# A change to a kernel

A Trainium2 kernel in raw Bass. Each change is traced through the code before it is run; then its result is given, and at the end why.

## The inputs

From the reference program:

~~~python
kernel_name = 'mk_flamingo_gated_d1_seqx_r2_9a1a53'
~~~

The reference program's inputs, by name, type and shape:

~~~text
x: float32 [8, 512, 512]
ctx_1024: float32 [8, 512, 512]
g_xattn: float32 [1]
g_ffn: float32 [1]
L0_xattn_w_sim: float32 [1536]
L0_xattn_b_sim: float32 [1]
L0_xattn_W_qv: float32 [2048, 512]
L0_xattn_b_qv: float32 [512]
L0_ffn_Wq: float32 [512, 512]
L0_ffn_Wk: float32 [512, 512]
L0_ffn_Ws: float32 [512, 40]
L0_ffn_Wd: float32 [512, 40]
L0_ffn_Wv: float32 [5, 512, 64]
L0_ffn_Wo: float32 [5, 64, 512]
~~~

## The kernel

This version passes the check below. Parts that the changes do not touch are left out, as marked.

~~~python
from contextlib import ExitStack
from dataclasses import dataclass
import concourse.bass as bass
from concourse import mybir
F32 = mybir.dt.float32
F32R = mybir.dt.float32r
I32 = mybir.dt.int32
BF16 = mybir.dt.bfloat16
ALU = mybir.AluOpType
ACT = mybir.ActivationFunctionType
AX_X = mybir.AxisListType.X
P = 128
EPS = 1e-5
PASSES = ((0, 0), (0, 1), (1, 0))
def mean_rstd(dve, part, stats, size, mean, work, rstd, done, count):
    both, diff, var, guess = work[:, 0:2], work[:, 2], work[:, 3], work[:, 4]
    def written(n):
        dve.wait_ge(done, count + n)
    if part == 0:
        by_kind = stats.rearrange("p t k -> p k t")
        dve.tensor_tensor(both, by_kind[:, 1:3], by_kind[:, 4:6], ALU.add).then_inc(done, 1)
        dve.tensor_tensor(diff, by_kind[:, 1], by_kind[:, 4], ALU.subtract).then_inc(done, 1)
# ... lines 23 to 45 left out
ROOT_PARTS = 14
ROOT_STEPS = 17
@dataclass
class Both:
    ident: object
    x1_norm: object
    x1_stats: object
# ... lines 53 to 75 left out
def cross_attention(nc, block, both, x, ctx, ctx_t, g_xattn, w_sim, w_sim_cols, b_sim, w_qv, b_qv, x1, w_vsd, wq, wk):
    B, T, D = x.shape
    NT, ND = T // P, D // P
    assert NT == ND == 4
    with ExitStack() as mem:
        def sb(name, shape, dt=F32):
            return mem.enter_context(nc.sbuf_tensor(name, shape, dt))
        def sem(name):
            return mem.enter_context(nc.semaphore(name))
        ident, x1_norm, x1_stats = both.ident, both.x1_norm, both.x1_stats
        stage, spare, x_sb, tmp = both.stage, both.spare, both.x_sb, both.tmp
        ones = sb("ones", [P, P])
# ... lines 88 to 126 left out
        ps_f = mem.enter_context(nc.psum_tensor("ps_f", [P, 2, D], F32))
        ps_s = mem.enter_context(nc.psum_tensor("ps_s", [P, 2, T], F32))
        ps_h = mem.enter_context(nc.psum_tensor("ps_h", [P, 2, T], F32))
        ps_t = mem.enter_context(nc.psum_tensor("ps_t", [P, 4, P], F32))
        ps_b = mem.enter_context(nc.psum_tensor("ps_b", [P, T], F32))
        cols_loaded = sem("cols_loaded")
        dots_loaded = sem("dots_loaded")
# ... lines 134 to 159 left out
        ew1_biased = sem("ew1_biased")
# ... lines 161 to 193 left out
        def of(dram, b):
            return dram[bass.ds(b, 1)].rearrange("o p t d -> (o p) t d")
        def cast_hi(act, pair, k, operand):
            return act.activation(pair[:, 0, k, :], operand[:, k, :], ACT.Copy)
        def take_lo(eng, pair, k, operand):
            return eng.tensor_tensor(pair[:, 1, k, :], operand[:, k, :], pair[:, 0, k, :].bitcast(F32), ALU.subtract)
        def stage_loaded(eng, b, t, use):
            eng.wait_ge(slot_loaded[t], b * (3 * 16) + use * 16 - 16)
        def first_x_loaded(eng, t):
            eng.wait_ge(slot_loaded[t], 16)
        def ctx_source(eng, b, t, first):
            if first:
                eng.wait_ge(c0_loaded[t], 16)
                return weh_raw
            stage_loaded(eng, b, t, 2)
            return stage
        def ctx_t_source(eng, b, k, first):
            if first:
                eng.wait_ge(ct0_loaded[k], 16)
                return x_sb
            stage_loaded(eng, b, k, 1)
            return stage
        e_sb = stage
        wh_raw, weh_raw = we_raw, wc_raw
        @block.sync
        def _(sp):
            def load_x(b, first=False, second=False):
                for t in range(NT):
                    if second:
                        sp.wait_ge(et_ps, t + 1)
                    elif not first:
                        sp.wait_ge(c_lo, b * NT - NT + t + 1)
                    sp.dma_start(stage[:, t, :], of(x_dram, b)[:, t, :]).then_inc(slot_loaded[t], 16)
            def load_ctx_t(b):
                for k in range(ND):
                    sp.wait_ge(et_ps, b * NT + k + 1)
                    sp.wait_ge(ew1_ready, b * NT + k + 1)
                    sp.dma_start(stage[:, k, :], of(ct_dram, b)[:, k, :]).then_inc(slot_loaded[k], 16)
            def load_ctx(b):
                for t in range(NT):
                    sp.wait_ge(ct_lo, b * ND + t + 1)
                    sp.dma_start(stage[:, t, :], of(c_dram, b)[:, t, :]).then_inc(slot_loaded[t], 16)
            def load_first_ctx_t():
                for k in range(ND):
                    sp.dma_start(x_sb[:, k, :], of(ct_dram, 0)[:, k, :]).then_inc(ct0_loaded[k], 16)
            def load_first_ctx():
                for t in range(NT):
                    sp.dma_start(weh_raw[:, t, :], of(c_dram, 0)[:, t, :]).then_inc(c0_loaded[t], 16)
            def load_residual(b):
                sp.dma_start(x_sb[:], of(x_dram, b)).then_inc(res_loaded, 16)
            def store(b, t):
                sp.wait_ge(x1_ready, b * NT + t + 1)
                sp.dma_start(of(x1_dram, b)[:, t, :], x_sb[:, t, :]).then_inc(x1_stored, 16)
            def next_loads(b, more):
                load_ctx_t(b + 1)
                load_ctx(b + 1)
                for t in range(NT - 2):
                    store(b, t)
                if more:
                    load_x(b + 2)
                for t in range(NT - 2, NT):
                    store(b, t)
                sp.wait_ge(x1_stored, (b + 1) * NT * 16)
                sp.wait_ge(x1_stats_done, (b + 1) * NT)
                load_residual(b + 1)
            load_x(0, True)
            sp.dma_start(w_cols[:], w_sim_cols).then_inc(cols_loaded, 16)
            load_first_ctx_t()
            sp.dma_start(w1_row[:], w_sim[0:D].partition_broadcast(P)).then_inc(dots_loaded, 16)
            sp.dma_start(bsim_col[:], b_sim.partition_broadcast(P)).then_inc(dots_loaded, 16)
            load_first_ctx()
            sp.dma_start(gate_raw[:], g_xattn.partition_broadcast(P)).then_inc(bias_loaded, 16)
            sp.dma_start(bias_row[:], b_qv.partition_broadcast(P)).then_inc(bias_loaded, 16)
            sp.dma_start(wh_raw[:], w_blocks[1]).then_inc(wh_loaded, 16)
            load_x(1, second=True)
            sp.wait_ge(c_lo, NT)
            sp.dma_start(weh_raw[:], w_blocks[2]).then_inc(weh_loaded, 16)
            sp.wait_ge(ct_lo, ND)
            load_residual(0)
            sp.wait_ge(w_lo, ND)
            sp.dma_start(we_raw[:], w_blocks[0]).then_inc(wraw_loaded, 16)
            sp.wait_ge(w_lo, 2 * ND)
            sp.dma_start(wc_raw[:], w_blocks[3]).then_inc(wraw_loaded, 16)
            with sp.Fori(0, B - 2) as b:
                next_loads(b, True)
            next_loads(B - 2, False)
            sp.wait_ge(c_lo, B * NT)
            sp.dma_start(stage[:], of(x1_dram, 0)).then_inc(ahead_loaded, 16)
            sp.wait_ge(wec_ready, B * ND)
            sp.dma_start(we_raw[:, :, 0:w_vsd.shape[1]], w_vsd.rearrange("(k p) n -> p k n", p=P)).then_inc(both.wx_loaded, 16)
            sp.dma_start(wc_raw[:], wq.rearrange("(k p) n -> p k n", p=P)).then_inc(both.wq_loaded, 16)
            sp.wait_ge(wec_lo, B * ND)
            sp.dma_start(tmp[:], wk.rearrange("(k p) n -> p k n", p=P)).then_inc(both.wk_loaded, 16)
            for t in range(NT):
                store(B - 1, t)
        @block.gpsimd
        def _(pool):
            pool.memset(ident[:], 0.0).then_inc(ident_ready, 1)
            pool.memset(ones[:], 1.0).then_inc(ident_ready, 1)
            pool.wait_ge(ident_ready, 2)
            pool.affine_select(out=ident[:], in_=ident[:], compare_op=ALU.not_equal, fill=1.0, base=0,
                               pattern=[[-1, P]], channel_multiplier=1).then_inc(ident_ready, 1)
            def ctx_lo(b, first=False):
                for t in range(NT):
                    pool.wait_ge(c_hi, b * NT + t + 1)
                    take_lo(pool, c_2, t, weh_raw if first else stage).then_inc(c_lo, 1)
            def weight_lo(pair, raw, before, tiles):
                for k in tiles:
                    pool.wait_ge(w_hi, before + k + 1)
                    take_lo(pool, pair, k, raw).then_inc(w_lo, 1)
            def row_lo(b, k):
                pool.wait_ge(et_hi, b * ND + k + 1)
                take_lo(pool, e_t2, k, e_t).then_inc(et_lo, 1)
            def rows_lo(b):
                for k in range(ND):
                    row_lo(b, k)
            def scaled_lo(b, k):
                pool.wait_ge(eh_hi, b * ND + k + 1)
                take_lo(pool, eh_t2, k, tmp).then_inc(eh_lo, 1)
            def rest(b):
                for k in range(ND):
                    scaled_lo(b, k)
                    if k:
                        add_bias(b, k - 1)
            def add_bias(b, t):
                if t == 0:
                    pool.wait_ge(bias_ready, 1)
                    pool.wait_ge(res_loaded, b * 16 + 16)
                pool.tensor_tensor(x_sb[:, t, :], x_sb[:, t, :], bias_row[:], ALU.add).then_inc(xb_ready, 1)
            pool.wait_ge(es_lo, NT - 1)
            ctx_lo(0, True)
            pool.wait_ge(newton, 2 * ROOT_STEPS)
            weight_lo(wh, wh_raw, 0, range(ND))
            weight_lo(weh, weh_raw, ND, range(ND))
            for k in range(ND):
                scaled_lo(0, k)
                row_lo(0, k)
            pool.wait_ge(wec_ready, ND)
            add_bias(0, 0)
            add_bias(0, 1)
            add_bias(0, 2)
            ctx_lo(1)
            add_bias(0, NT - 1)
            rows_lo(1)
            with pool.Fori(0, B - 2) as b:
                rest(b + 1)
                ctx_lo(b + 2)
                add_bias(b + 1, NT - 1)
                rows_lo(b + 2)
            rest(B - 1)
            add_bias(B - 1, NT - 1)
            for k in range(ND):
                pool.wait_ge(both.wq_hi, k + 1)
                take_lo(pool, c_t2, k, wc_raw).then_inc(both.wq_lo, 1)
        def turned_e(t):
            return ps_s[:, 0, :].rearrange("p (k t) -> p k t", k=ND) if t % 2 else ps_t[:]
        first_turned = [ps_t[:]] + [bank.rearrange("p (k t) -> p k t", k=ND)
                                    for bank in (ps_f[:, 0, :], ps_f[:, 1, :], ps_h[:, 0, :])]
        turned_y = [ps_h[:, 0, :], ps_s[:, 0, :], ps_s[:, 1, :], ps_t[:].rearrange("p k t -> p (k t)")]
        @block.scalar
        def _(act):
            def copy_e(b, t, first=False):
                act.wait_ge(et_ps, b * NT + t + 1)
                act.activation(e_t[:, :, t * P:(t + 1) * P], first_turned[t] if first else turned_e(t),
                               ACT.Copy).then_inc(et_copied, 1)
            def first_scaled_hi(t):
                cols = slice(t * P, (t + 1) * P)
                act.wait_ge(es_ready, t + 1)
                act.activation(es_t2[:, 0, :, cols], tmp[:, :, cols], ACT.Copy).then_inc(es_hi, 1)
            def ctx_t_hi(b, k, first):
                cast_hi(act, c_t2, k, ctx_t_source(act, b, k, first)).then_inc(ct_hi, 1)
            def scaled_e_hi(b, k):
                act.wait_ge(es_ready, b * ND + k + 1)
                act.activation(es_t2[:, 0, k, :], tmp[:, k, :], ACT.Copy).then_inc(es_hi, 1)
            def ctx_hi(b, first, tiles=range(NT)):
                for t in tiles:
                    cast_hi(act, c_2, t, ctx_source(act, b, t, first)).then_inc(c_hi, 1)
            def weights_hi(pair, raw, loaded, tiles):
                act.wait_ge(loaded, 16)
                for k in tiles:
                    cast_hi(act, pair, k, raw).then_inc(w_hi, 1)
            def rows_hi(b, tiles):
                for k in tiles:
                    act.activation(e_t2[:, 0, k, :], e_t[:, k, :], ACT.Copy).then_inc(et_hi, 1)
            def softmax_exp(b, t):
                act.wait_ge(nmax_ready, b * NT + t + 1)
                if t >= 2:
                    act.wait_ge(at_ps, b * NT + t - 1)
                act.activation(a_sb[:, t % 2, :], ps_s[:, t % 2, :], ACT.Exp, bias=nmax[:, t:t + 1],
                               accum_out=den[:, t:t + 1]).then_inc(a_exp, 1)
            def probs_hi(b, t):
                act.wait_ge(at_ps, b * NT + t + 1)
                act.activation(a_t2[:, 0, :, t * P:(t + 1) * P], ps_t[:], ACT.Copy).then_inc(at_hi, 1)
            def normalise(b, t):
                act.wait_ge(rden_ready, b * NT + t + 1)
                act.activation(a_sb[:, t % 2, :], a_sb[:, t % 2, :], ACT.Copy, scale=rden[:, t:t + 1]).then_inc(a_ready, 1)
            def softmax(b):
                for t in range(NT + 1):
                    if t < NT:
                        softmax_exp(b, t)
                    if t:
                        probs_hi(b, t - 1)
            def attended(b, first, more):
                if not first:
                    act.wait_ge(feat_ps, b * NT)
                    rows_hi(b, range(ND))
                for k in range(ND):
                    act.wait_ge(ht_ps, b * ND + k + 1)
                    act.activation(h_t2[:, 0, k, :], ps_h[:, k % 2, :], ACT.Copy).then_inc(ht_hi, 1)
                    if k == int(first):
                        act.wait_ge(b_dve, b * 6 + 4)
                        act.activation(bexp[:], mtot[:], ACT.Exp, bias=ngmax[:, 0:1],
                                       accum_out=bsum[:, 0:1]).then_inc(bexp_ready, 1)
                    act.wait_ge(eh_ready, b * ND + k + 1)
                    act.activation(eh_t2[:, 0, k, :], tmp[:, k, :], ACT.Copy).then_inc(eh_hi, 1)
                for k in range(ND):
                    act.wait_ge(wec_ready, b * ND + k + 1)
                    act.activation(wec[:, 0, k, :], tmp[:, k, :], ACT.Copy).then_inc(wec_hi, 1)
                    if more and k in (1, 2):
                        if k == 1:
                            act.wait_ge(hc_ready, b * ND + ND)
                            act.wait_ge(et_lo, b * ND + ND)
                        copy_e(b + 1, k - 1)
            def front(b):
                for t in range(2, NT):
                    copy_e(b, t)
                for k in range(ND):
                    ctx_t_hi(b, k, False)
                    scaled_e_hi(b, k)
                ctx_hi(b, False)
            def first_softmax():
                for k in range(ND):
                    ctx_t_hi(0, k, True)
                first_scaled_hi(0)
                copy_e(0, 0, True)
                ctx_hi(0, True, (0, 1))
                first_scaled_hi(1)
                copy_e(0, 1, True)
                softmax_exp(0, 0)
                first_scaled_hi(2)
                normalise(0, 0)
                copy_e(0, 2, True)
                softmax_exp(0, 1)
                probs_hi(0, 0)
                first_scaled_hi(3)
                normalise(0, 1)
                copy_e(0, 3, True)
                probs_hi(0, 1)
                softmax_exp(0, 2)
                normalise(0, 2)
                ctx_hi(0, True, (2, 3))
                probs_hi(0, 2)
                softmax_exp(0, 3)
                normalise(0, 3)
                probs_hi(0, 3)
                weights_hi(wh, wh_raw, wh_loaded, range(ND))
                rows_hi(0, range(ND))
                act.wait_ge(bias_loaded, 2 * 16)
                act.activation(gate[:], gate_raw[:], ACT.Tanh).then_inc(gate_ready, 1)
                act.wait_ge(gate_ready, 1)
                act.activation(bias_row[:], bias_row[:], ACT.Copy, scale=gate[:, 0:1]).then_inc(bias_ready, 1)
                weights_hi(weh, weh_raw, weh_loaded, range(ND))
            first_softmax()
            attended(0, True, True)
            with act.Fori(0, B - 2) as b:
                front(b + 1)
                softmax(b + 1)
                attended(b + 1, False, True)
            front(B - 1)
            softmax(B - 1)
            attended(B - 1, False, False)
            act.wait_ge(ahead_loaded, 16)
# ... lines 466 to 482 left out
        def _(dve):
            def row_stats(b, t, first=False):
                if first:
                    first_x_loaded(dve, t)
                else:
                    stage_loaded(dve, b, t, 0)
                dve.bn_stats(stats[:, t, :], stage[:, t, :]).then_inc(stats_done, 1)
            def root(b, part):
                if part == 0:
                    dve.wait_ge(stats_done, b * NT + NT)
                mean_rstd(dve, part, stats[:], D, mean[:], work[:], rstd[:], newton, b * ROOT_STEPS)
            def normalise_x(b, t):
                if t == 0:
                    dve.wait_ge(newton, b * ROOT_STEPS + ROOT_STEPS)
                dve.tensor_scalar(e_sb[:, t, :], e_sb[:, t, :], mean[:, t:t + 1], rstd[:, t:t + 1],
                                  ALU.subtract, ALU.mult).then_inc(e_ready, 1)
            def row_dot(b, t):
                dve.wait_ge(e_ready, b * NT + t + 1)
                if t >= 2:
                    dve.wait_ge(ew1_ready, b * NT + t - 1)
                dve.tensor_tensor_reduce(out=junk[:, t % 2, :], in0=e_sb[:, t, :], in1=w1_row[:], scale=1.0,
                                         scalar=0.0, op0=ALU.mult, op1=ALU.add,
                                         accum_out=ew1[:, t:t + 1]).then_inc(ew1_ready, 1)
            def ctx_t_lo(b, k, first):
                dve.wait_ge(ct_hi, b * ND + k + 1)
                take_lo(dve, c_t2, k, x_sb if first else stage).then_inc(ct_lo, 1)
            def scaled_e(b, k):
                dve.wait_ge(wec_lo, b * ND - ND + k + 1)
                dve.tensor_scalar(tmp[:, k, :], e_t[:, k, :], w3_col[:, k:k + 1], w2_col[:, k:k + 1],
                                  ALU.mult, ALU.add).then_inc(es_ready, 1)
            def scaled_e_lo(b, k):
                dve.wait_ge(es_hi, b * ND + k + 1)
                take_lo(dve, es_t2, k, tmp).then_inc(es_lo, 1)
            def first_scaled(t):
                dve.wait_ge(et_ps, t + 1)
                if t == 0:
                    dve.wait_ge(cols_loaded, 16)
                for k in range(ND):
                    last = dve.tensor_scalar(tmp[:, k, t * P:(t + 1) * P], first_turned[t][:, k, :], w3_col[:, k:k + 1],
                                             w2_col[:, k:k + 1], ALU.mult, ALU.add)
                last.then_inc(es_ready, 1)
            def first_scaled_lo(t):
                cols = slice(t * P, (t + 1) * P)
                dve.wait_ge(es_ready, t + 1)
                dve.wait_ge(es_hi, t + 1)
                dve.tensor_tensor(es_t2[:, 1, :, cols], tmp[:, :, cols], es_t2[:, 0, :, cols].bitcast(F32),
                                  ALU.subtract).then_inc(es_lo, 1)
            def row_dots(b):
                for t in range(NT):
                    row_dot(b, t)
                bias_dots(b)
            def first_dots():
                dve.wait_ge(ew1_ready, NT)
                dve.wait_ge(dots_loaded, 2 * 16)
                dve.tensor_scalar(ew1[:], ps_b[:, 0:NT], bsim_col[:, 0:1], None, ALU.add).then_inc(ew1_biased, 1)
            def bias_dots(b):
                dve.wait_ge(ew1_ready, b * NT + NT)
                dve.tensor_scalar(ew1[:], ew1[:], bsim_col[:, 0:1], None, ALU.add).then_inc(ew1_biased, 1)
# ... lines 541 to 554 left out
            def row_max(b, t):
                dve.wait_ge(s_ready, b * NT + t + 1)
                dve.tensor_reduce(nmax[:, t:t + 1], ps_s[:, t % 2, :], AX_X, ALU.max, negate=True).then_inc(
                    nmax_ready, 1)
            def invert(b, t):
                dve.wait_ge(a_exp, b * NT + t + 1)
                dve.reciprocal(rden[:, t:t + 1], den[:, t:t + 1]).then_inc(rden_ready, 1)
            def normalise(b, t):
                invert(b, t)
                dve.wait_ge(rden_ready, b * NT + t + 1)
                dve.tensor_scalar(a_sb[:, t % 2, :], a_sb[:, t % 2, :], rden[:, t:t + 1], None,
                                  ALU.mult).then_inc(a_ready, 1)
            def probs_lo(b, t):
                dve.wait_ge(at_hi, b * NT + t + 1)
                dve.tensor_tensor(a_t2[:, 1, :, t * P:(t + 1) * P], ps_t[:],
                                  a_t2[:, 0, :, t * P:(t + 1) * P].bitcast(F32), ALU.subtract).then_inc(at_lo, 1)
            def row_totals(b):
                dve.wait_ge(nmax_ready, b * NT + NT)
                dve.wait_ge(ew1_biased, b + 1)
                dve.scalar_tensor_tensor(mtot[:], nmax[:], -1.0, ew1[:], ALU.mult, ALU.add).then_inc(b_dve, 1)
            def row_totals_max(b):
                dve.wait_ge(b_dve, b * 6 + 1)
                dve.reduce_max(pmax[:], mtot[:], AX_X).then_inc(b_dve, 1)
# ... lines 578 to 610 left out
                    root(1, part)
                probs_lo(0, 3)
                first_dots()
                row_totals(0)
                row_totals_max(0)
                for part in range(5, ROOT_PARTS):
                    root(1, part)
            def softmax(b, more):
                stats_after = {0: (0, 1), 1: (2, 3)}
                root_after = {2: range(7), 3: range(7, ROOT_PARTS)}
                row_max(b, 0)
                row_max(b, 1)
                for t in range(NT):
                    normalise(b, t)
                    if 2 <= t + 1 < NT:
                        row_max(b, t + 1)
                    if t == NT - 1:
                        row_totals(b)
                    if more:
                        for t_next in stats_after.get(t, ()):
                            row_stats(b + 1, t_next)
                        for part in root_after.get(t, ()):
                            root(b + 1, part)
                    probs_lo(b, t)
                    if t == 0:
                        residual(b - 1, 2)
                    if t == 1:
                        x1_row_stats(b - 1, 2)
                row_totals_max(b)
            def row_share(b, k):
                dve.tensor_tensor_reduce(out=junk[:, k % 2, :], in0=e_t[:, k, :], in1=ps_b[:], scale=1.0, scalar=0.0,
                                         op0=ALU.mult, op1=ALU.add, accum_out=hc[:, k:k + 1]).then_inc(hc_ready, 1)
            def attended(b, first, more):
                dve.wait_ge(b_pe, b * 4 + 1)
                dve.tensor_reduce(gmax[:], ps_b[0:1, 0:P], AX_X, ALU.max, negate=True).then_inc(b_dve, 1)
                if not first:
                    residual(b - 1, NT - 1)
                    x1_row_stats(b - 1, NT - 1)
                late = int(first)
                for k in range(ND):
                    if k == late:
                        dve.wait_ge(b_pe, b * 4 + 2)
                        dve.tensor_copy(ngmax[:], ps_b[:, 0:1]).then_inc(b_dve, 1)
                    elif k == 1 + late:
                        dve.wait_ge(b_pe, b * 4 + 3)
                        dve.reciprocal(rtot[:], ps_b[:, 0:1]).then_inc(b_dve, 1)
                        dve.wait_ge(b_dve, b * 6 + 5)
                        dve.tensor_scalar(batt[:], bexp[:], rtot[:, 0:1], None, ALU.mult).then_inc(b_dve, 1)
                    dve.wait_ge(ht_hi, b * ND + k + 1)
                    dve.tensor_tensor(h_t2[:, 1, k, :], ps_h[:, k % 2, :], h_t2[:, 0, k, :].bitcast(F32),
                                      ALU.subtract).then_inc(ht_lo, 1)
                    dve.tensor_tensor(tmp[:, k, :], ps_h[:, k % 2, :], e_t[:, k, :], ALU.mult).then_inc(eh_ready, 1)
                    if more and k < ND - 1:
                        normalise_x(b + 1, k)
                    if k == ND - 2 + late:
                        dve.wait_ge(b_pe, b * 4 + 4)
                        row_share(b, 0)
                for k in range(1, ND):
                    if k >= 2:
                        dve.wait_ge(hc_ready, b * ND + k - 1)
                    row_share(b, k)
                if more:
                    normalise_x(b + 1, ND - 1)
                dve.wait_ge(wraw_loaded, 2 * 16)
                for k in range(ND + 1):
                    if k < ND:
                        dve.wait_ge(hc_ready, b * ND + k + 1)
                        dve.wait_ge(eh_lo, b * ND + k + 1)
                        dve.scalar_tensor_tensor(tmp[:, k, :], wc_raw[:, k, :], hc[:, k:k + 1], we_raw[:, k, :],
                                                 ALU.mult, ALU.add).then_inc(wec_ready, 1)
                    if k:
                        dve.wait_ge(wec_hi, b * ND + k)
                        take_lo(dve, wec, k - 1, tmp).then_inc(wec_lo, 1)
                if not first:
                    keep_stats(b - 1)
                    dve.wait_ge(all_stats_done, b)
            def residual(b, t):
                dve.wait_ge(xb_ready, b * NT + t + 1)
                dve.wait_ge(feat_ps, b * NT + t + 1)
                dve.scalar_tensor_tensor(x_sb[:, t, :], ps_f[:, t % 2, :], gate[:, 0:1], x_sb[:, t, :],
                                         ALU.mult, ALU.add).then_inc(x1_ready, 1)
            def x1_row_stats(b, t):
                dve.wait_ge(x1_ready, b * NT + t + 1)
                dve.bn_stats(x1_stats[:, t, :], x_sb[:, t, :]).then_inc(x1_stats_done, 1)
            def keep_stats(b):
                dve.wait_ge(x1_stats_done, b * NT + NT)
                dve.tensor_scalar(all_stats[:, bass.ds(b * NT, NT), :], x1_stats[:], 1.0, None,
                                  ALU.mult).then_inc(all_stats_done, 1)
            for t in range(NT):
                row_stats(0, t, True)
            for part in range(ROOT_PARTS):
                root(0, part)
            first_softmax()
            attended(0, True, True)
            with dve.Fori(0, B - 2) as b:
                front(b + 1)
                softmax(b + 1, True)
                attended(b + 1, False, True)
            front(B - 1)
            softmax(B - 1, False)
            attended(B - 1, False, False)
            before = slice(0, (B - 1) * NT)
            for part in range(ROOT_PARTS):
                mean_rstd(dve, part, all_stats[:], D, all_mean[:], all_work[:], x1_norm[:, 0, before], x1_newton, 0)
            dve.wait_ge(x1_newton, ROOT_STEPS)
            dve.scalar_tensor_tensor(x1_norm[:, 1, before], all_mean[:], -1.0, x1_norm[:, 0, before], ALU.mult,
                                     ALU.mult).then_inc(x1_newton, 1)
            for t in range(NT):
                residual(B - 1, t)
                x1_row_stats(B - 1, t)
                if t == 1:
                    for k in range(ND):
                        dve.wait_ge(both.wx_hi, k + 1)
                        dve.tensor_tensor(c_2[:, 1, k, 0:w_vsd.shape[1]], we_raw[:, k, 0:w_vsd.shape[1]],
                                          c_2[:, 0, k, 0:w_vsd.shape[1]].bitcast(F32), ALU.subtract).then_inc(both.wx_lo, 1)
                    for t_next in range(NT):
                        cols = slice(t_next * P, (t_next + 1) * P)
                        dve.wait_ge(both.yt_hi, t_next + 1)
                        dve.tensor_tensor(es_t2[:, 1, :, cols], turned_y[t_next].rearrange("p (k t) -> p k t", k=ND),
                                          es_t2[:, 0, :, cols].bitcast(F32), ALU.subtract).then_inc(both.yt_lo, 1)
        @block.tensor
        def _(pe):
            pe.wait_ge(ident_ready, 3)
            def product(out, left, right, start, stop, ready=None):
                n = 0
                for k in range(ND):
                    if ready:
                        ready(k)
                    for l, r in PASSES:
                        n += 1
                        last = pe.matmul(out, left(l, k), right(r, k), start=start and n == 1,
                                         stop=stop and n == ND * len(PASSES))
                return last
            def fill(times):
                for _ in range(times):
                    pe.transpose(ps_b[:, 0:P], ident[:], ident[:])
            def turn_e(b, t, first=False):
                pe.wait_ge(e_ready, b * NT + t + 1)
                if t >= 2 and not first:
                    pe.wait_ge(et_copied, b * NT + t - 1)
                turned = first_turned[t] if first else turned_e(t)
                for k in range(ND):
                    last = pe.transpose(turned[:, k, :], e_sb[:, t, k * P:(k + 1) * P], ident[:])
                last.then_inc(et_ps, 1)
            def first_dots(t):
                pe.wait_ge(et_copied, t + 1)
                for k in range(ND):
                    last = pe.matmul(ps_b[:, t:t + 1], e_t[:, k, t * P:(t + 1) * P], w1_col[:, k:k + 1], start=k == 0,
                                     stop=k == ND - 1)
                last.then_inc(ew1_ready, 1)
            def scores(b, t, first=False):
                def ready(k):
                    if not first:
                        pe.wait_ge(es_lo, b * ND + k + 1)
                    pe.wait_ge(ct_lo, b * ND + k + 1)
                if first:
                    pe.wait_ge(es_lo, t + 1)
                if t >= 2:
                    pe.wait_ge(a_exp, b * NT + t - 1)
                product(ps_s[:, t % 2, :], lambda l, k: es_t2[:, l, k, t * P:(t + 1) * P],
                        lambda r, k: c_t2[:, r, k, :], True, True, ready if t == 0 else None).then_inc(s_ready, 1)
            def turn_a(b, t, first):
                pe.wait_ge(a_ready, b * NT + t + 1)
                if first:
                    pe.wait_ge(et_copied, t + 1)
                elif t == 0:
                    pe.wait_ge(et_copied, b * NT + NT)
                if t:
                    pe.wait_ge(at_lo, b * NT + t)
                for k in range(NT):
                    last = pe.transpose(ps_t[:, k, :], a_sb[:, t % 2, k * P:(k + 1) * P], ident[:])
                last.then_inc(at_ps, 1)
            def attend(b, k):
                if k == 0:
                    pe.wait_ge(at_lo, b * NT + NT)
                    pe.wait_ge(c_lo, b * NT + NT)
                if k >= 2:
                    pe.wait_ge(eh_ready, b * ND + k - 1)
                product(ps_h[:, k % 2, :], lambda l, j: c_2[:, l, j, k * P:(k + 1) * P],
                        lambda r, j: a_t2[:, r, j, :], True, True).then_inc(ht_ps, 1)
            def row_weights(b, step):
                if step == 0:
                    pe.wait_ge(b_dve, b * 6 + 2)
                    pe.transpose(ps_b[0:1, 0:P], pmax[:], ident[:]).then_inc(b_pe, 1)
                elif step == 1:
                    pe.wait_ge(b_dve, b * 6 + 3)
                    pe.matmul(ps_b[:, 0:1], ones[0:1, :], gmax[:], start=True, stop=True).then_inc(b_pe, 1)
                elif step == 2:
                    pe.wait_ge(bexp_ready, b + 1)
                    pe.matmul(ps_b[:, 0:1], ones[:], bsum[:], start=True, stop=True).then_inc(b_pe, 1)
                else:
                    pe.wait_ge(b_dve, b * 6 + 6)
                    for t in range(NT):
                        last = pe.matmul(ps_b[:, t * P:(t + 1) * P], batt[:, t:t + 1].broadcast_to([P, P]), ident[:],
                                         start=True, stop=True)
                    last.then_inc(b_pe, 1)
            def feats(b, t, part):
                out = ps_f[:, t % 2, :]
                cols = slice(t * P, (t + 1) * P)
                if part == 0:
                    if t >= 2:
                        pe.wait_ge(x1_ready, b * NT + t - 1)
                    pe.wait_ge(w_lo, ND)
                    product(out, lambda l, k: h_t2[:, l, k, cols], lambda r, k: wh[:, r, k, :], True, False,
                            lambda k: pe.wait_ge(ht_lo, b * ND + k + 1))
                elif part == 1:
                    pe.wait_ge(w_lo, 2 * ND)
                    product(out, lambda l, k: eh_t2[:, l, k, cols], lambda r, k: weh[:, r, k, :], False, False,
                            lambda k: pe.wait_ge(eh_lo, b * ND + k + 1))
                else:
                    pe.wait_ge(wec_lo, b * ND + ND)
                    pe.wait_ge(et_lo, b * ND + ND)
                    product(out, lambda l, k: e_t2[:, l, k, cols], lambda r, k: wec[:, r, k, :], False,
                            True).then_inc(feat_ps, 1)
            def turn_y(t):
                pe.wait_ge(both.y_act, t + 1)
                if t == 0:
                    pe.wait_ge(eh_ready, B * ND)
                for k in range(ND):
                    last = pe.transpose(turned_y[t][:, k * P:(k + 1) * P], stage[:, t, k * P:(k + 1) * P], ident[:])
                last.then_inc(both.yt_ps, 1)
            LAST_FEATS = [(2, 2), (3, 0), (3, 1), (3, 2)]
            def first_feats(b, more, first=False):
                for k in range(ND):
                    if not first:
                        row_weights(b, k)
                    attend(b, k)
                    if first:
                        row_weights(b, k)
                for n, (t, part) in enumerate([(0, 0), (1, 0), (0, 1), (1, 1), (0, 2), (1, 2)]):
                    feats(b, t, part)
                    if more:
                        for t_next in {0: (0,), 1: (1,), 2: (2, 3)}.get(n, ()):
                            turn_e(b + 1, t_next)
                for part in range(2):
                    feats(b, 2, part)
                    if not more:
                        turn_y(2 * part)
                        turn_y(2 * part + 1)
            def softmax(b, first):
                scores(b, 0, first)
                if first:
                    turn_e(0, 2, True)
                    turn_e(0, 3, True)
                for t in range(NT):
                    if t + 1 < NT:
                        scores(b, t + 1, first)
                    if not first and t != 1:
                        feats(b - 1, *LAST_FEATS[max(t - 1, 0)])
                    if first and t == 0:
                        first_dots(0)
                    if first and t == NT - 1:
                        first_dots(1)
                        first_dots(2)
                    turn_a(b, t, first)
                if first:
                    first_dots(NT - 1)
                else:
                    feats(b - 1, *LAST_FEATS[-1])
            pe.wait_ge(stats_done, 3)
            fill(18)
            turn_e(0, 0, True)
            turn_e(0, 1, True)
            fill(12)
            softmax(0, True)
            first_feats(0, True, True)
            softmax(1, False)
            with pe.Fori(1, B - 1) as b:
                first_feats(b, True)
                softmax(b + 1, False)
            first_feats(B - 1, False)
            for t, part in LAST_FEATS:
                feats(B - 1, t, part)
def expert_attention(nc, block, both, x1, g_ffn, wk, wo, out):
    B, T, D = x1.shape
    NT, ND = T // P, D // P
    H, DH = 8, 64
    NV = wo.shape[0]
    E = NV // DH
    NL = H * E
    NX = NV + 2 * NL
    PAIRS = H // 2
    KZ = -(-NV // P)
    SCALE = float(DH) ** -0.5
    assert NT == ND == 4 and 2 * DH == P and H * DH == D
    LAST = KZ - 1
    HALF = NV - LAST * P
    assert 2 * HALF == P
    STEPS = H * NT
    BANKS = 4
    PAIR = 2 * NT
    ROUNDS = STEPS // BANKS
    SCORES, BEFORE, TURNS, BEHIND, AFTER = range(5)
    PLACES = range(5)
    def head_tile(n):
        return n // PAIR * 2 + n % 2, n % PAIR // 2
    AT = {}
    for t in range(NT):
        AT["turn_y", t] = ((-3, BEHIND), (-3, BEHIND), (-2, BEFORE), (-2, BEFORE))[t]
        AT["experts", t] = ((-2, BEFORE), (-2, BEHIND), (-2, BEHIND), (0, BEFORE))[t]
        AT["result", t] = ((12, BEFORE), (12, BEFORE), (12, BEHIND), (12, BEHIND))[t]
    for p in range(PAIRS):
        AT["q", p] = ((-1, BEFORE), (0, BEHIND), (2, BEFORE), (3, BEFORE))[p]
        AT["k", p] = ((-1, BEFORE), (1, BEFORE), (2, BEHIND), (5, BEFORE))[p]
        AT["values", p] = ((3, AFTER), (5, AFTER), (7, BEHIND), (9, BEHIND))[p]
        AT["turn_o", p] = ((4, AFTER), (6, AFTER), (8, AFTER), (10, BEFORE))[p]
    for k in range(KZ):
        AT["turn_z", k] = (11, BEHIND)
    OUT_AT = (4, 6, 8, 10)
    COEFFICIENTS_AT = (3, 5, 7, 8)
    PRODUCTS_AT = (5, 7, 9, 10)
    LAST_SUMS_AT = (10, 11)
    NORMALISE_AT = -3
    COPY_LAST_AT = 11
    CUT = 5
    assert all(CUT - ROUNDS <= n < CUT + ROUNDS for n, place in AT.values())
    def units_at(n, *places):
        return [what for what, at in AT.items() if at[0] == n and at[1] in places]
    RING = 3
    ORDER = [what for n in range(CUT, CUT + ROUNDS) for place in PLACES
             for what in units_at(n, place) + units_at(n - ROUNDS, place) if what[0] != "values"]
    AHEAD = [what for what in ORDER if AT[what][0] < CUT]
    assert len(ORDER) % RING == 0
    def bank_of(what):
        return ORDER.index(what) % RING
    with ExitStack() as mem:
        def sb(name, shape, dt=F32):
            return mem.enter_context(nc.sbuf_tensor(name, shape, dt))
        def sem(name):
            return mem.enter_context(nc.semaphore(name + "_2"))
        ident, x1_norm, x1_stats, stage, spare = both.ident, both.x1_norm, both.x1_stats, both.stage, both.spare
        gate = sb("gate_2", [P, 1])
        gate_raw = sb("gate_raw_2", [P, 1])
        wq2 = both.c_t2
        wk2 = sb("wk2", [P, 2, ND, D], F32R)
        wx2 = both.c_2[:, :, :, 0:NX]
        wo2 = sb("wo2", [P, 2, KZ, D], F32R)
        y_t2 = both.es_t2
        q2 = sb("q2", [P, 2, 2, T], F32R)
        k2 = sb("k2", [P, 2, 2, T], F32R)
        xv = sb("xv", [P, NT, E, DH])
        logits = sb("logits", [P, 2, E, NT * H])
        beaten = sb("beaten", [P, 2, E, E, NT * H], BF16)
        halves = sb("halves", [P, 2 * E, 2, NT * H], BF16)
        pick = sb("pick", [P, 2, E, NT, H])
        sig = sb("sig", [P, E, NT * H])
        coef = sb("coef", [P, H, NT, E])
        v_acc = spare[:, 0].rearrange("p q (t a k) -> p q t a k", t=NT, a=2)
        probs = both.tmp
        pt = sb("pt", [P, 4, NT, T])
        x_res, (o_t, v_tmp) = both.x_sb, (spare[:, 1, i, :] for i in range(2))
        v_tmp = v_tmp.rearrange("p (t a k) -> p t a k", t=NT, a=2)
        z_all = sb("z", [P, NT, KZ * P])
        z = z_all[:, :, 0:NV]
        z_tmp = sb("z_tmp", [P, 2, NT, E, DH])
        z_t2 = sb("z_t2", [P, 2, KZ, T], F32R)
        norm = sb("norm", [P, 2, NT])
        last_mean = sb("last_mean", [P, NT])
        last_work = sb("last_work", [P, 5, NT])
        nmax = sb("nmax_2", [P, STEPS])
        den = sb("den_2", [P, H, NT])
        rden = sb("rden_2", [P, H, NT])
        ps_s = mem.enter_context(nc.psum_tensor("ps_s_2", [P, BANKS, T], F32))
        ps_o = mem.enter_context(nc.psum_tensor("ps_o_2", [P, T], F32))
        ps_r = mem.enter_context(nc.psum_tensor("ps_r_2", [P, RING, D], F32))
        gate_loaded = sem("gate_loaded")
        cleared = sem("cleared")
        gate_ready = sem("gate_ready")
        x1_loaded = sem("x1_loaded")
        xres_loaded = sem("xres_loaded")
        out_stored = sem("out_stored")
        wo_loaded = [sem(f"wo_loaded{k}") for k in range(KZ)]
        w_hi = {name: sem(name + "_hi") for name in ("wk", "wo")}
        w_lo = {"wx": both.wx_lo, "wq": both.wq_lo, **{name: sem(name + "_lo") for name in ("wk", "wo")}}
        y_act, yt_ps, yt_hi, yt_lo = both.y_act, both.yt_ps, both.yt_hi, both.yt_lo
        norm_ready = sem("norm_ready")
        last_newton = sem("last_newton")
        ex_ps = sem("ex_ps")
        xv_ready = sem("xv_ready")
        logits_ready = sem("logits_ready")
        compared = sem("compared")
        gates = sem("gates")
        sig_exp = sem("sig_exp")
        pick_ready = sem("pick_ready")
        mask_ready = sem("mask_ready")
        q_ps = sem("q_ps")
        q_hi = sem("q_hi")
        q_lo = sem("q_lo")
        k_ps = sem("k_ps")
        k_hi = sem("k_hi")
        k_lo = sem("k_lo")
        v_steps = sem("v_steps")
        s_ready = sem("s_ready")
# ... lines 1004 to 1024 left out
        WEIGHT_TILES = [(name, k) for name in ("wk", "wo") for k in range(KZ if name == "wo" else ND)]
        def of(dram, b):
            return dram[bass.ds(b, 1)].rearrange("o p t d -> (o p) t d")
        def own_rows(name, half, k):
            return slice(0, HALF if (name, half, k) == ("wo", 1, LAST) else P)
        def weight_tile(name, half, k):
            return weights[name][own_rows(name, half, k), half, k, :]
        wo_raw = z_tmp[:].rearrange("p a t e k -> p (a t e k)")[:, 0:KZ * D].rearrange("p (k n) -> p k n", k=KZ)
        raw = {"wk": probs, "wo": wo_raw}
        def passing(name, half, k):
            return raw[name][own_rows(name, half, k), k, :]
        SPLIT_AT = {"wk": CUT - ROUNDS, "wo": CUT - ROUNDS + 1}
        WO_LO_AT = SPLIT_AT["wo"] + 1
        def first_end(eng):
            eng.wait_ge(both.feat_ps, B * NT)
            eng.wait_ge(both.x1_ready, B * NT)
        def take_weight_lo(eng, name, k):
            eng.wait_ge(w_hi[name], k + 1)
            eng.tensor_tensor(weight_tile(name, 1, k), passing(name, 1, k),
                              weights[name][own_rows(name, 1, k), 0, k, :].bitcast(F32),
                              ALU.subtract).then_inc(w_lo[name], 1)
        def head_rows(a):
            return slice(a * DH, a * DH + DH)
        COMPARISONS, GATES = 2 * (E - 1), 5
        V_STEPS = 2 * E - 1
        POOL_SUMS, LAST_PAIR = H - 3, PAIRS - 1
        @block.sync
        def _(sp):
            def load_x1(b):
                sp.dma_start(stage[:], of(x1_dram, b)).then_inc(x1_loaded, 16)
            def load_residual(b):
                sp.dma_start(x_res[:], of(x1_dram, b)).then_inc(xres_loaded, 16)
            def store(b):
                for t in range(NT):
                    sp.wait_ge(out_ready, NT + b * NT + t + 1)
                    sp.dma_start(of(out_dram, b)[:, t, :], x_res[:, t, :]).then_inc(out_stored, 16)
            def steady(b, more):
                if more:
                    sp.wait_ge(yt_ps, b * NT + 2 * NT)
                    load_x1(b + 2)
                store(b)
                sp.wait_ge(out_stored, (b + 1) * NT * 16)
                load_residual(b + 1)
# ... lines 1068 to 1111 left out
            def mix_sums(b, p):
                for h in (2 * p, 2 * p + 1):
                    if h:
                        pool.wait_ge(z_dve, b * H + h + 1)
                        if h >= 2:
                            pool.wait_ge(z_pool, b * POOL_SUMS + h - 1)
                        zv = z.rearrange("p t (e k) -> p t e k", e=E)
                        pool.tensor_tensor(zv, zv, z_tmp[:, h % 2], ALU.add).then_inc(z_pool, 1)
            def rest(b, first=False):
                for p in range(1, PAIRS):
                    mix_values(b, p, first)
                for p in range(LAST_PAIR - 1):
                    mix_sums(b, p)
# ... lines 1125 to 1133 left out
            def take_weights(name):
                for k in range(weights[name].shape[2]):
                    if name == "wo":
                        act.wait_ge(wo_loaded[k], 32 if k == LAST else 16)
                    elif k == 0:
                        act.wait_ge(both.wk_loaded, 16)
                    act.activation(weight_tile(name, 0, k), passing(name, 0, k), ACT.Copy).then_inc(w_hi[name], 1)
            def normalise(b, tiles):
                act.wait_ge(norm_ready, b)
                act.wait_ge(x1_loaded, b * 16)
                for t in tiles:
                    act.activation(stage[:, t, :], stage[:, t, :], ACT.Identity, bias=norm[:, 1, t:t + 1],
                                   scale=norm[:, 0, t:t + 1]).then_inc(y_act, 1)
            def scores_exp(b, n, first):
                act.wait_ge(nmax_ready, b * STEPS + n + 1)
                if n >= BANKS or not first:
                    act.wait_ge(pt_ps, b * STEPS + n - BANKS + 1)
                h, t = head_tile(n)
                act.activation(probs[:, n % BANKS, :], ps_s[:, n % BANKS, :], ACT.Exp, bias=nmax[:, n:n + 1],
                               accum_out=den[:, h, t:t + 1]).then_inc(p_exp, 1)
            def probs_copy(b, n, first):
                h, t = head_tile(n)
                act.wait_ge(pt_ps, b * STEPS + n + 1)
                if t == 0 and (h >= 4 or not first):
                    act.wait_ge(o_ps, b * PAIRS + h // 2 - 1)
                act.activation(pt[:, h % 4, :, t * P:(t + 1) * P],
                               ps_s[:, n % BANKS, :].rearrange("p (k t) -> p k t", k=NT), ACT.Copy).then_inc(pt_ready, 1)
            def out_copy(b, p, first):
                act.wait_ge(o_ps, b * PAIRS + p + 1)
                if p or not first:
                    act.wait_ge(to_ps, b * PAIRS + p)
                act.activation(o_t[:], ps_o[:], ACT.Copy).then_inc(o_ready, 1)
# ... lines 1166 to 1192 left out
            def copy_last(b):
                act.wait_ge(z_ready, b * 2 + 2)
                act.activation(z_all[:, :, NV:KZ * P], z_all[:, :, NV - HALF:NV], ACT.Copy).then_inc(z_copied, 1)
# ... lines 1196 to 1219 left out
            def units_hi(b, units, first):
                for name, i in units:
                    if name != "values" and not (first and name == "turn_y"):
                        part_hi(b, name, i, first)
# ... lines 1224 to 1243 left out
            def last_norm(part):
                last = slice((B - 1) * NT, B * NT)
                if part < ROOT_PARTS:
                    mean_rstd(dve, part, x1_stats[:], D, last_mean[:], last_work[:], x1_norm[:, 0, last], last_newton, 0)
                else:
                    dve.wait_ge(last_newton, ROOT_STEPS)
                    dve.scalar_tensor_tensor(x1_norm[:, 1, last], last_mean[:], -1.0, x1_norm[:, 0, last], ALU.mult,
                                             ALU.mult).then_inc(last_newton, 1)
            def take_norm(b):
                dve.wait_ge(last_newton, ROOT_STEPS + 1)
                dve.wait_ge(y_act, b * NT)
                dve.tensor_scalar(norm[:], x1_norm[:, :, bass.ds(b * NT, NT)], 1.0, None, ALU.mult).then_inc(norm_ready, 1)
            def row_max(b, n):
                dve.wait_ge(s_ready, b * STEPS + n + 1)
                dve.tensor_reduce(nmax[:, n:n + 1], ps_s[:, n % BANKS, :], AX_X, ALU.max, negate=True).then_inc(nmax_ready, 1)
# ... lines 1259 to 1270 left out
            def mix_sum(b, h):
                dve.wait_ge(z_dve, b * H + h + 1)
                if h == 2 * LAST_PAIR:
                    dve.wait_ge(z_pool, (b + 1) * POOL_SUMS)
                else:
                    dve.wait_ge(z_ready, b * 2 + 1)
                zv = z.rearrange("p t (e k) -> p t e k", e=E)
                dve.tensor_tensor(zv, zv, z_tmp[:, h % 2], ALU.add).then_inc(z_ready, 1)
            def row_sums(b, p):
                dve.wait_ge(p_exp, b * STEPS + PAIR * p + PAIR)
                heads = slice(2 * p, 2 * p + 2)
                dve.reciprocal(rden[:, heads, :], den[:, heads, :]).then_inc(rden_ready, 1)
            def coefficients(b, p):
                heads = slice(2 * p, 2 * p + 2)
                dve.wait_ge(rden_ready, b * PAIRS + p + 1)
                if p == 0:
                    dve.wait_ge(mask_ready, b + 1)
                dve.tensor_tensor(coef[:, heads], pick[:, 1, :, :, heads].rearrange("p e t h -> p h t e"),
                                  rden[:, heads, :].unsqueeze(3).broadcast_to([P, 2, NT, E]),
                                  ALU.mult).then_inc(coef_ready, 1)
# ... lines 1291 to 1335 left out
            def count_values(b):
                dve.tensor_scalar(sig[:], sig[:], 1.0, None, ALU.add).then_inc(gates, 1)
            def invert(b):
                dve.wait_ge(gates, b * GATES + 4)
                dve.reciprocal(sig[:], sig[:]).then_inc(gates, 1)
# ... lines 1341 to 1383 left out
            def units_lo(b, units, first):
                for name, i in units:
                    if name != "values" and not (first and name == "turn_y"):
                        part_lo(b, name, i)
# ... lines 1388 to 1407 left out
        def _(pe):
# ... lines 1409 to 1438 left out
            def shared(b, name, n, first, last):
# ... lines 1440 to 1446 left out
                if name == "turn_y":
                    pe.wait_ge(y_act, b * NT + n + 1)
                    for k in range(ND):
                        end = pe.transpose(ps[:, k * P:(k + 1) * P], stage[:, n, k * P:(k + 1) * P], ident[:])
                    end.then_inc(yt_ps, 1)
                elif name in "qk":
# ... lines 1453 to 1470 left out
                elif name == "turn_o":
                    pe.wait_ge(o_ready, b * PAIRS + n + 1)
                    for t in range(NT):
                        end = pe.transpose(ps[:, t * P:(t + 1) * P], o_t[:, t * P:(t + 1) * P], ident[:])
                    end.then_inc(to_ps, 1)
                elif name == "turn_z":
# ... lines 1477 to 1480 left out
                    for t in range(NT):
                        end = pe.transpose(ps[:, t * P:(t + 1) * P], z_all[:, t, n * P:(n + 1) * P], ident[:])
                    end.then_inc(zt_ps, 1)
                else:
# ... lines 1485 to 1507 left out
            def turn_probs(b, n):
                pe.wait_ge(p_exp, b * STEPS + n + 1)
                for k in range(NT):
                    end = pe.transpose(ps_s[:, n % BANKS, k * P:(k + 1) * P], probs[:, n % BANKS, k * P:(k + 1) * P],
                                       ident[:])
                end.then_inc(pt_ps, 1)
            def values(b, p, first):
# ... lines 1515 to 1544 left out
def program(nc, x, ctx, ctx_t, g_xattn, g_ffn, w_sim, w_sim_cols, b_sim, w_qv, b_qv, wq, wk, w_vsd, wo, x1, out):
    B, T, D = x.shape
    NT, ND = T // P, D // P
    with ExitStack() as mem:
        def sb(name, shape, dt=F32):
            return mem.enter_context(nc.sbuf_tensor(name, shape, dt))
        def sem(name):
            return mem.enter_context(nc.semaphore(name))
        both = Both(
            ident=sb("ident", [P, P]), x1_norm=sb("x1_norm", [P, 2, B * NT]), x1_stats=sb("x1_stats", [P, NT, 6]),
            x_sb=sb("x_sb", [P, NT, D]), stage=sb("stage", [P, NT, D]), spare=sb("spare", [P, 2, ND, D]),
            tmp=sb("tmp", [P, ND, T]), c_t2=sb("c_t2", [P, 2, ND, T], F32R), c_2=sb("c_2", [P, 2, NT, D], F32R),
# ... lines 1557 to 1564 left out
def kernel(x, ctx_1024, g_xattn, g_ffn, L0_xattn_w_sim, L0_xattn_b_sim, L0_xattn_W_qv, L0_xattn_b_qv,
# ... lines 1566 to 1571 left out
    D = x.shape[2]
# ... lines 1573 to 1591 left out
    for name, a in arrays.items():
        a = np.ascontiguousarray(a)
        feed[f"in_{name}"] = a
        args[name] = nc.dram_tensor(f"in_{name}", a.shape, mybir.dt.from_np(a.dtype), kind="ExternalInput").ap()
    out = nc.dram_tensor("out_dram", x.shape, F32, kind="ExternalOutput").ap()
    x1 = nc.dram_tensor("x1_dram", x.shape, F32, kind="Internal").ap()
# ... lines 1598 to 1601 left out
~~~

## The check

Each version is built for the chip and then run in the instruction-level simulator with its race detector on. The run must end, and the outputs must be finite and agree with the reference within bounds. A version can fail by a data race, a semaphore race, a deadlock, NaN or inf, wrong values, a read of memory that it has not written, or a refusal by the build. The simulator fills memory that was never written with NaN and refuses most reads of bytes that still belong to an earlier tile.

## Change 1, to the kernel above

~~~diff
--- before.py
+++ after.py
@@ -327,6 +327,7 @@
             weight_lo(weh, weh_raw, ND, range(ND))
             for k in range(ND):
                 scaled_lo(0, k)
+            for k in range(ND):
                 row_lo(0, k)
             pool.wait_ge(wec_ready, ND)
             add_bias(0, 0)
@@ -860,11 +861,16 @@
                     if first and t == 0:
                         first_dots(0)
                     if first and t == NT - 1:
+                        fill(3)
                         first_dots(1)
+                        fill(3)
                         first_dots(2)
+                        fill(3)
                     turn_a(b, t, first)
                 if first:
+                    fill(3)
                     first_dots(NT - 1)
+                    fill(4)
                 else:
                     feats(b - 1, *LAST_FEATS[-1])
             pe.wait_ge(stats_done, 3)
~~~

### Trace

1. The diff, in order.
   - Hunk 1 (gpsimd): batch 0's loop of `scaled_lo(0, k)` / `row_lo(0, k)` pairs becomes two loops. Touches `eh_t2`, `e_t2`, `tmp`, `e_t`, and the order of `eh_lo` and `et_lo`.
   - Hunk 2 (tensor, `softmax`, `first` only): at t = 3, `fill(3)` before `first_dots(1)`, between it and `first_dots(2)`, and after that. Touches `ps_b[:, 0:P]`.
   - Same hunk, after the t loop: `fill(3)` before and `fill(4)` after `first_dots(NT - 1)`. Same columns; no semaphore.

2. Hunk 1: can the later `row_lo` close a cycle? The old Pool order was eh0, et0, eh1, et1 and so on; the new one is eh0..eh3, et0..et3. `scaled_lo(0, 3)` waits `eh_hi` >= 4. ACT reaches this in `attended(0)` through `ht_ps` and `eh_ready`, plus `b_dve` >= 4 at k = 1. PE supplies `ht_ps` from `attend`, which waits on `at_lo`, `c_lo` and `eh_ready`. DVE's own loop waits on `ht_hi` and `b_pe`. None of these waits on `et_lo`. The first users of `et_lo` are ACT's `act.wait_ge(et_lo, b * ND + ND)` at k = 1 of the wec loop and PE's part 2, and both come after the eh work. Pool posts et0..et3 before its own `wec_ready` wait. `et_hi` comes from `rows_hi(0, ...)`, ahead of `attended`. No cycle forms.

3. Hunk 1: are the bytes still protected? `tmp[:, k, :]` is overwritten only after `eh_lo` >= k + 1. `e_t` is overwritten by `copy_e(1, 0)` only after `et_lo` >= 4, and readers of `e_t2` wait on the same count. Each semaphore keeps its count and its single incrementing engine, so this hunk is sound.

4. Hunk 2: is the added operation legal? `pe.transpose(ps_b[:, 0:P], ident[:], ident[:])` is a form already used, SBUF to PSUM in F32, and `ident` is complete through `pe.wait_ge(ident_ready, 3)`. The question is what lies in columns 0 to 127 of `ps_b`.

5. `first_dots(t)` writes `ps_b[:, t:t + 1]`, so its four results sit in columns 0 to 3, inside the filled span. PE order at the end of batch 0's softmax:
   - t = 0: dots(0) to column 0, `ew1_ready` = 1.
   - t = 3: fill(3) replaces column 0; dots(1), `ew1_ready` = 2; fill(3) replaces column 1; dots(2), `ew1_ready` = 3; fill(3) replaces column 2; `turn_a(0, 3)`.
   - after the loop: fill(3); dots(3), `ew1_ready` = 4; fill(4) replaces column 3.
   The kernel's earlier `fill(18)` and `fill(12)` precede every dot and destroy nothing.

6. Who reads these columns? DVE's `first_dots` does `dve.wait_ge(ew1_ready, NT)`, then `dve.tensor_scalar(ew1[:], ps_b[:, 0:NT], ...)`. The fourth increment is attached to the last matmul of dots(3), before fill(4). Could another wait cover fill(4)? The printed DVE tail is `probs_lo(0, 3)`, `first_dots()`. The former waits `at_hi` >= 4, which leads back to `at_ps` from `turn_a(0, 3)`, also before fill(4). `dots_loaded` is a DMA count. The first PE increment after fill(4) is `ht_ps` from `attend(0, 0)`, on which neither of these DVE calls waits.

7. In the other direction, does PE wait for the DVE read before fill(4)? dots(3) waits only `et_copied` >= 4, and the fill waits on nothing. PE's `b_dve` >= 2 wait in `row_weights(0, 0)` comes later. So four PE writes and a DVE read of the same bank are unordered both ways. The Trainium skill's PSUM page says that TensorE writing and VectorE reading one bank and quadrant together raises a collision, and asks for a semaphore guard by bank. The ACT and DVE round trip after `turn_a(0, 3)` probably gives the fills time to finish, but that is timing, not order.

8. Values: if the fills finish first, DVE reads columns 0 to 3 of the identity, finite, in place of the w1 dots. Even if it beats fill(4), columns 0 to 2 are already replaced. `row_totals` carries this into the `bexp` softmax of batch 0. The Pool lines stay clean.

9. Part of DVE's `first_softmax` is left out, but its printed end holds the deciding reads. Two faults stand: an unordered write and read of `ps_b`, present on every schedule, and lost dots, seen only when outputs are compared. The race should be reported first, during the run; wrong values rank second.

Verdict before the run: it fails with a data race (chance of passing: 2 in 100).

### Result

The version failed with a data race.

~~~text
PsumBankConflict: PSUM bank conflict (core 0): DVE READ(ps_b) and the earlier PE WRITE(ps_b) both use PSUM bank 7, partitions 0-31, and nothing orders them: the earlier instruction is PE instruction #142 and engine DVE is only synchronized with PE instructions through #138.
Prior Instruction I-1624 :  PE Matmult out=[dt.float32@ps_b_set:[[512, 128], [1, 128]]] in=[dt.float32@ident_set:[[128, 128], [1, 128]], dt.float32@ident_set:[[128, 128], [1, 128]]] start_tensor_calc=True stop_tensor_calc=True is_transpose=True tile_size=(128, 128) tile_position=(0, 0) 
Current Instruction I-884 : DVE TensorScalarPtr wait:S[dots_loaded]>=32 out=[dt.float32@ew1_set:[[4, 128], [1, 4]]] in=[dt.float32@ps_b_set:[[512, 128], [1, 4]], dt.float32@bsim_col_set:[[1, 128], [1, 1]]] op0=AluOpType.add reverse0=False op1=AluOpType.bypass reverse1=False apply_transpose=False is_tensor_scalar_addr=False is_scalar_tensor_tensor=False is_tensor_tensor_scan=False negate_second_output=False  update:S[ew1_biased]++1
~~~

## Trying a fix

Step 7 found it: PE #142 is the last transpose of fill(4), #138 the last matmul of dots(3), and DVE's read of ps_b is ordered only through #138. Step 5's lost dots share the target. Give the fills another bank; ps_h[:, 1] is idle until attend(0, 1) on printed lines.

~~~diff
--- before.py
+++ after.py
@@ -745,5 +745,5 @@
             def fill(times):
                 for _ in range(times):
-                    pe.transpose(ps_b[:, 0:P], ident[:], ident[:])
+                    pe.transpose(ps_h[:, 1, 0:P], ident[:], ident[:])
             def turn_e(b, t, first=False):
                 pe.wait_ge(e_ready, b * NT + t + 1)
~~~

All fills leave ps_b, so its four dot columns survive and its next PE write waits for b_dve >= 2, after the DVE read. attend(0, 1) follows on the same queue and overwrites the filled columns with a starting product before ht_ps reaches 2. No count or space changes. The remaining risk is a left-out DVE line that uses ps_h[:, 1] during the first softmax, which seems unlikely; the split Pool loop traces clean. Chance of passing: 93 in 100.

The patched version passed the check.

The run confirms that the moved fills clear the race and leave outputs within bounds; the patched version was not run on a chip. The patch cures both faults, adds no wait, and keeps every fill at its place in PE order. The earlier `fill(18)` and `fill(12)` move to `ps_h[:, 1]` too. That no left-out line uses that bank then was a guess, which the run bears out. The Pool split was not tested alone.

## Why change 1 failed

The rule is in the message and on the Trainium skill's PSUM page: order two engines by bank and quadrant, not by address. `ps_b` is one bank of 512 columns, so other columns of it would not free `fill(4)` from the DVE read. Before the change, PE's next write to `ps_b` after the last dots was `row_weights(0, 0)`, whose `b_dve` wait put it behind that read.

A chip is exposed too: by that page an overlapping write and read raise `PSUM_COLLISION` and can return wrong data. Whether they would overlap in time was not run. The dots in columns 0 to 2 would be lost there regardless of timing.

The trace in hindsight. Steps 6 and 7 decided it, and both hold. The message settles the doubt in step 6 about another covering wait, since DVE's synchronisation ends at the last dots. Step 7's "probably gives the fills time to finish" was a guess about timing and remains not run. Step 9 noted the partly unseen DVE `first_softmax`. The second fault, dots in columns 0 to 2 replaced by identity values, is real by the code but was not run alone; the patched version lacks it because its fills write `ps_h[:, 1, 0:P]`. The patched version leaves the Pool reordering of steps 2 and 3 in place, and it passed.

To carry over. When filler PE transposes are added around results in a shared PSUM bank, check that each filler comes before the increment the reader waits on or after a wait for that read, or give it a bank in which every access by another engine is ordered before or after it. Check separately that its columns miss the results still unread; disjoint columns do not replace the ordering.
